# A change to a kernel

A Trainium2 kernel in raw Bass. Each change is traced through the code before it is run; then its result is given, and at the end why.

## The inputs

From the reference program:

~~~python
kernel_name = 'mk_adj_preln_d2_adj_256_403b32'
_drawn_inputs = setup_inputs
def setup_inputs(seed: int = 0):
    np.random.seed(seed)
    _w = jnp.asarray
    def _rec_inputs():
        import jax
        import jax.numpy as jnp
        _gk = jax.random.key(seed)
        x = -0.0005146 + 1 * jax.random.normal(jax.random.fold_in(_gk, 1), (8, 2048, 256), jnp.float32)
        _a = jax.random.bernoulli(jax.random.fold_in(_gk, 2), 0.015625, (8, 2048, 2048))
        _a = jnp.logical_or(_a, jnp.swapaxes(_a, -1, -2))
        _a = jnp.logical_or(_a, jnp.eye(2048, dtype=bool))
        adj = _a.astype(jnp.int32)
        return x, adj
    x, adj = _rec_inputs()
    def _L0_gnn_setup():
        import jax, jax.numpy as jnp
        import numpy as np
        B, N, C, OUT, S = (4, 2048, 256, 256, 25)
        DENSITY = 0.008
        key = jax.random.key(seed)
        kA, kX, kW = jax.random.split(key, 3)
        A = jax.random.bernoulli(kA, DENSITY, (B, N, N)).astype(jnp.int32)
        X = jax.random.normal(kX, (B, N, C), dtype=jnp.float32)
        W = jax.random.normal(kW, (2 * C, OUT), dtype=jnp.float32) * np.float32(1.0 / np.sqrt(2 * C))
        b = jnp.zeros((OUT,), dtype=jnp.float32)
        return {'A': A, 'X': X, 'W': W, 'b': b}
    _L0_gnn_all = _L0_gnn_setup()
    _L0_gnn_in = {k: v for k, v in _L0_gnn_all.items() if k in ('W', 'b', )}
    del _L0_gnn_all
    def _L1_gnn_setup():
        import jax, jax.numpy as jnp
        import numpy as np
        NEG_INF = -1000000000000.0
        ALPHA = 0.2
        key = jax.random.key(seed)
        k1, k2, k3, k4, k5 = jax.random.split(key, 5)
        B, N, Cin, Cout = (8, 2048, 256, 256)
        x = jax.random.normal(k1, (B, N, Cin), dtype=jnp.float32)
        mask = jax.random.randint(k2, (B, N, N), 0, 2, dtype=jnp.int32)
        W = jax.random.normal(k3, (Cout, Cin), dtype=jnp.float32) * Cin ** (-0.5)
        a = jax.random.normal(k4, (2, Cout), dtype=jnp.float32) * Cout ** (-0.5)
        bias = jax.random.normal(k5, (Cout,), dtype=jnp.float32)
        return {'x': x, 'mask': mask, 'W': W, 'a': a, 'bias': bias}
    _L1_gnn_all = _L1_gnn_setup()
    _L1_gnn_in = {k: v for k, v in _L1_gnn_all.items() if k in ('W', 'a', 'bias', )}
    del _L1_gnn_all
    return {
        "x": x,
        "adj": adj,
        "L0_gnn_W": _L0_gnn_in["W"],
        "L0_gnn_b": _L0_gnn_in["b"],
        "L1_gnn_W": _L1_gnn_in["W"],
        "L1_gnn_a": _L1_gnn_in["a"],
        "L1_gnn_bias": _L1_gnn_in["bias"],
    }
def setup_inputs(seed=0):
    import zlib
    import numpy as np
    out = dict(_drawn_inputs(seed))
    spreads = {'L0_gnn_b': (0.0, 0.1)}
    factors = {'L1_gnn_a': 2.941}
    for name, (base, spread) in spreads.items():
        noise = np.random.default_rng([zlib.crc32(name.encode()), seed]).standard_normal(out[name].shape)
        drawn = base * np.exp(spread * noise) if base else spread * noise
        out[name] = jnp.asarray(drawn.astype(out[name].dtype))
    for name, factor in factors.items():
        out[name] = (out[name] * factor).astype(out[name].dtype)
    return out
~~~

## The kernel

This version passes the check below. Parts that the changes do not touch are left out, as marked.

~~~python
from contextlib import ExitStack
import numpy as np
import concourse.bass as bass
from concourse import mybir
ALU = mybir.AluOpType
ACT = mybir.ActivationFunctionType
AX = mybir.AxisListType
BF16 = mybir.dt.bfloat16
F32 = mybir.dt.float32
I32 = mybir.dt.int32
P = 128
B, N, C = 8, 2048, 256
S = 25
T = 4
QR = T * P
ROWS = B * N
QUADS = ROWS // QR
QB = N // QR
NJ = N // P
LAG = QB
AHEAD = QB + 1
TRING = 2 * QB
RING = 2 * QB
GB = 8
NG = N // GB
TOP = 32
HW = C + 4
KC = C // P
EPS = 1e-5
SLOPE = 0.2
BIG = float(2 ** 40)
RISE = 1.0 - SLOPE
FAR = float(2 ** 60)
LONE = BIG - float(np.float32(RISE)) * FAR
PADKEY = -1000.0
BR = N + 1
SW = S
WORD = 2.0 ** 15
TOP_WORD = 2.0 ** 23
C_ID, C_BASE, C_J, C_POW, C_CODE = 0, P, P + NG, P + NG + GB, P + NG + 2 * GB
C_ALL = C_CODE + QUADS
STEPS = {
# ... lines 43 to 51 left out
LAST = QUADS - 1
KNOWN = (QB - 1) * (T // 2)
TASKS = [(LAST - 4, 0, NJ // 2), (LAST - 3, 0, KNOWN), (LAST - 2, 0, KNOWN),
         (LAST - 3, KNOWN, NJ // 2 - KNOWN), (LAST - 1, 0, NJ // 2),
         (LAST - 2, KNOWN, NJ // 2 - KNOWN), (LAST, 0, NJ // 2)]
FINISHED = [LAST - 4, LAST - 3, LAST - 1, LAST - 2, LAST]
TASK_AT = [NJ // 2 * (LAST - 4) + sum(n for _, _, n in TASKS[:k]) for k in range(len(TASKS))]
def shape_constants():
    c = np.zeros((P, C_ALL), np.float32)
    c[:, C_ID:C_ID + P] = np.eye(P)
    c[:, C_BASE:C_BASE + NG] = TOP_WORD + (NG - 1 - np.arange(NG)) * WORD + (2.0 ** GB - 1)
    c[:, C_J:C_J + GB] = np.arange(GB) + (TOP_WORD / WORD - 1) * GB
    c[:, C_POW:C_POW + GB] = 2.0 ** np.arange(GB)
    for q in range(QUADS):
        c[:, C_CODE + q] = BR * (q // QB % (TRING // QB)) + N + 0.25
    return c
class Uses:
    def __init__(self, **per_step):
        self.per_step = per_step
        self.n = 0
    def start(self, s, lo):
        self.n = 0
        for kind, uses in self.per_step.items():
            first, last = STEPS[kind]
            if lo > last:
                self.n = self.n + uses * (last - first + 1)
            elif lo >= first:
                self.n = self.n + (s - first) * uses
    def next(self):
        self.n = self.n + 1
        return self.n
class Count:
    def __init__(self, done=0):
        self.k = done
    def next(self):
        self.k += 1
        return self.k
def bank1_uses():
    return Uses(attend=2, gather=T, project=1)
def bank2_uses():
    return Uses(gather=T, index=2)
def two_layers(nc, x, adj, w0, b0, w1, a1, bias1, consts, out, table, xmid, nmask):
# ... lines 94 to 98 left out
    with ExitStack() as ctx:
        def sb(name, shape, dt):
            return ctx.enter_context(nc.sbuf_tensor(name, shape, dt))
        def psum(name, shape, dt):
            return ctx.enter_context(nc.psum_tensor(name, shape, dt))
        def sem(name):
            return ctx.enter_context(nc.semaphore(name))
# ... lines 106 to 118 left out
        word_base = cst[:, C_BASE:C_BASE + NG]
        near = sb("near", [P, 2, S, C], F32)
        hid = sb("hid", [P, RING * T, HW], F32)
        a2_all = sb("a2_all", [P, RING * QR], F32)
# ... lines 123 to 134 left out
        o_q = sb("o_q", [P, T, C], F32)
        agg = sb("agg", [P, 2, C], F32)
        key = sb("key", [P, 2, NG], F32)
        key2 = sb("key2", [P, 2, NG], F32)
# ... lines 139 to 171 left out
        bank1 = psum("bank1", [P, 512], F32)
        highest = psum("highest", [P, 2 * C], F32)
        bank1_b = bank1[:, :].bitcast(BF16)
        wgt_flat = wgt[:, :, :].rearrange("p a b -> p (a b)")
# ... lines 176 to 180 left out
        bias_p = o_flat.bitcast(BF16)[0:3, 4 * C + 4:6 * C + 6]
        x_first = near[:, 0, 0:NJ, :]
        h_first = near[:, 1, 0:NJ, :]
        near_b = near[:, :, :, :].rearrange("p a k c -> p (a k c)").bitcast(BF16)[:, 0:2 * T * N]
        nm_near = near_b.rearrange("p (t n) -> p t n", n=N)
        nm_adj = adj_i[:, :, :].rearrange("p a n -> p (a n)").bitcast(BF16).rearrange("p (t n) -> p t n", n=N)
# ... lines 187 to 201 left out
        cat_t = h2_t[:, 0, :]
        zeros = agg[0:1, 0, :]
        cst_in, w_in, bias_in = sem("cst_in"), sem("w_in"), sem("bias_in")
        bias_step, bias_made = sem("bias_step"), sem("bias_made")
# ... lines 206 to 211 left out
        near_in = [sem("near_in0"), sem("near_in1")]
# ... lines 213 to 220 left out
        ix_step = sem("ix_step")
        mx_step = sem("mx_step")
        idx_ready = sem("idx_ready")
        nm_made = sem("nm_made")
# ... lines 225 to 251 left out
        def schedule(engine, step):
            edges = sorted({s for first, last in STEPS.values() for s in (max(first, 0), last + 1)})
            for lo, hi in zip(edges, edges[1:]):
                stages = {kind for kind, (first, last) in STEPS.items() if first <= lo <= last}
                if hi - lo == 1:
                    step(lo, lo, stages)
                else:
                    with engine.Fori(lo, hi) as s:
                        step(s, lo, stages)
# ... lines 261 to 278 left out
            def store_table(q):
                sp.wait_ge(h_made, T * (q - QB) + T)
                sp.nop(nofuse=True)
                sp.dma_start(table_quad(q % TRING), x_ln[:, :, :]).then_inc(table_out, 16)
            def load_x_ln(q):
                sp.wait_ge(table_out, 16 * (q - QB))
                sp.nop(nofuse=True)
                sp.dma_start(x_ln[:, :, :], quad(x_r, q)).then_inc(xln_in, 16)
            def load_adj(q, t):
                if not (isinstance(q, int) and q == 0 and t < 2):
                    sp.wait_ge(nm_made, T * q + t - 1)
                    sp.nop(nofuse=True)
                sp.dma_start(adj_i[:, t % 2, :], tile(adj_r, q, t)).then_inc(adj_in[t % 2], 16)
            def turned_masks(a, c):
                if c > 1:
                    sp.wait_ge(pen_made, NJ * a + 2 * c - 2)
                    sp.nop(nofuse=True)
                for t in range(T):
                    sp.dma_start_transpose(nm_c[:, c % 2, :, t * P:(t + 1) * P],
                                           nm_q[:, t, 2 * c * P:2 * (c + 1) * P]).then_inc(nm_c_in[c % 2], 16)
# ... lines 299 to 363 left out
            def attended(a):
                n = LAST - 4 + FINISHED.index(a)
                sp.wait_ge(out_made, n + 2)
                sp.dma_start(quad(out_r, a), o_q[:, :, :]).then_inc(out_out, 16)
                sp.wait_ge(out_out, 16 * (n + 1))
# ... lines 369 to 395 left out
        def _(pool):
# ... lines 397 to 430 left out
            def step(s, lo, stages):
# ... lines 432 to 435 left out
                for t in range(T):
# ... lines 437 to 440 left out
                    for k in range(S):
                        attention(s, stages, t, k)
                        pool.indirect_dma_start(
                            out=near[:, t % 2, k, :], out_offset=None, in_=table,
                            in_offset=bass.IndirectOffsetOnAxis(ap=idx[:, t, k:k + 1], axis=0),
                        ).then_inc(near_in[t % 2], 16)
# ... lines 447 to 449 left out
        def _(act):
# ... lines 451 to 457 left out
            def setup_weights():
# ... lines 459 to 472 left out
                ins.then_inc(set_act, 1)
            def index_masks(q, pair, first, places=(0, 1)):
                for u in places:
                    t = 2 * pair + u
                    act.wait_ge(adj_in[u], 16 * (2 * q + pair + 1))
                    if not (first and pair == 0):
                        act.wait_ge(nm_out[u], 16 * (2 * q + pair))
                        act.wait_ge(packed, 2 * q + pair)
                    by_tile = adj_i[:, u, :].rearrange("p (q r t) -> p q t r", q=QB, t=T)
                    nc.scalar.activation(nm_t[:, u, :].rearrange("p (q t r) -> p q t r", q=QB, t=T), by_tile,
                                         ACT.Relu, bias=BIG_B, scale=-BIG).then_inc(nm_made, 1)
                for u in places:
                    t = 2 * pair + u
                    act.wait_ge(nm_made, T * q + t + 1)
                    act.dma_start(tile(nmask, q, t), nm_t[:, u, :]).then_inc(nm_out[u], 16)
            def normalise(q, first_col, src, dst, ready, made):
                act.wait_ge(ready, q + 1)
                for t in range(T):
                    c = first_col + t
                    nc.scalar.activation(dst[:, t, :], src[:, t, :], ACT.Relu, bias=shift[:, c:c + 1],
                                         scale=rstd[:, c:c + 1]).then_inc(made, 1)
            def project(q, normalised=h2_q, between=lambda: None):
                normalise(q, T, x1_q, normalised, ln2_ready, h2_made)
                act.wait_ge(proj_pe, 2 * q + 1)
                nc.scalar.activation(h2_t[:, :, :], acc[:, 0:KC, :], ACT.Copy).then_inc(h2t_made, 1)
                between()
                act.wait_ge(b1_full, b1.next())
                nc.scalar.activation(a2_all[:, bass.ds((q % RING) * QR, QR)], bank1[:, :], ACT.Copy
                                     ).then_inc(b1_free, 1)
            def hidden(q):
                act.wait_ge(proj_pe, 2 * q + 2)
                nc.scalar.activation(hid[:, bass.ds((q % RING) * T, T), 1:C + 3], acc[:, :, 0:C + 2], ACT.Copy
                                     ).then_inc(hid_made, 1)
            def leaky(h, j, row, rises):
                act.wait_ge(wgt_made, h + 1)
                nc.scalar.activation(pen[:, j % 2, :], row, ACT.Relu, bias=rises[:, j:j + 1], scale=RISE
                                     ).then_inc(lin_made, 1)
            def weights(h, j, slopes):
                act.wait_ge(wgt_used, h + 1)
                act.wait_ge(pen_made, h + 1)
                nc.scalar.activation(wgt_part(j), pen[:, j % 2, :], ACT.Exp, bias=slopes[:, j:j + 1]
                                     ).then_inc(wgt_made, 1)
            def rising_part(a, j):
                c = j // 2
                act.wait_ge(nm_c_in[c % 2], 16 * T * (NJ // 4 * a + c // 2 + 1))
                leaky(NJ * a + j, j, a1_b[:, :], a2_rise)
            def chunk(a, c):
                for j in (2 * c, 2 * c + 1):
                    weights(NJ * a + j, j, a2_slope)
                    if j + 2 < NJ:
                        rising_part(a, j + 2)
            def row_scores(to):
                act.wait_ge(b1_full, b1.next())
                nc.scalar.activation(to, bank1[:, :], ACT.Copy).then_inc(b1_free, 1)
            def row_maxima(to, read=lambda: None):
                act.wait_ge(b1_full, b1.next())
                read()
                nc.scalar.activation(to, bank1_b[0:3, 0:QR], ACT.Copy).then_inc(b1_free, 1)
            def maxima_read():
                act.sem_inc(rows_read, 1)
            def task_setup(k):
                row_scores(a1_rows[k % 3])
                row_maxima(m_rows[k % 3], maxima_read)
            def task_part(k, i):
                rises = rise_last if k > 0 else a2_rise
                j = 2 * TASKS[k][1] + i
                leaky(2 * TASK_AT[k] + i, j, a1_rows[k % 3], rises)
            def task_starts(k, i):
                if i == 0:
                    act.wait_ge(b1_free, b1.n + 1)
                    if k == 1:
                        act.wait_ge(cols_made, 1)
                task_part(k, i)
            def rescaling(i):
                act.wait_ge(dist_made, i + 1)
                nc.scalar.activation(scale_p[:, i, :], scale_p[:, i, :], ACT.Exp).then_inc(scale_made, 1)
# ... lines 549 to 586 left out
            def cat_copy():
                act.wait_ge(b1_full, b1.next())
                nc.scalar.activation(cat_t, bank1[:, :], ACT.Copy).then_inc(b1_free, 1)
            def step(s, lo, stages):
                b1.start(s, lo)
                a = s - LAG
                def attended(c):
                    if "attend" in stages:
                        chunk(a, c)
                def gathered():
                    if "gather" in stages:
                        cat_copy()
# ... lines 599 to 608 left out
                if "index" in stages:
                    index_masks(s + 1, 0, False)
                if "table_rows" in stages:
                    normalise(s, 0, x_ln, x_ln, ln1_ready, h_made)
# ... lines 613 to 620 left out
                if "index" in stages:
                    index_masks(s + 1, 1, False, (0,))
                for c in range(1, 8):
                    attended(c)
                    if "index" in stages and c == 1:
                        index_masks(s + 1, 1, False, (1,))
                    if c in (3, 7):
                        gathered()
# ... lines 629 to 631 left out
            BIG_B = big_c[:, :]
# ... lines 633 to 635 left out
            for t in range(NJ):
                nc.scalar.activation(h_first[:, t, :], x_first[:, t, :], ACT.Relu, bias=shift[:, t:t + 1],
                                     scale=rstd[:, t:t + 1]).then_inc(first_made, 1)
            index_masks(0, 1, True)
            normalise(0, 0, x_ln, x_ln, ln1_ready, h_made)
            setup_weights()
            schedule(act, step)
            b1.start(LAST, LAST)
            last_quad()
        @block.vector
        def _(dve):
            b2 = bank2_uses()
            nc.vector.memset(agg[:, 0, :], 0.0).then_inc(set_done, 1)
            nc.vector.memset(ones_f[:, :], 1.0).then_inc(set_done, 1)
            nc.vector.memset(big_c[:, :], BIG).then_inc(set_done, 1)
            nc.vector.memset(ones_b[:, :], 1.0)
            nc.vector.memset(hid[:, :, 0:1], 1.0)
            nc.vector.memset(bias_3[:, 2 * C:2 * C + 2], 0.0)
            dve.wait_ge(cst_in, 16)
            nc.vector.tensor_copy(pow_i[:, :], cst[:, C_POW:C_POW + GB]).then_inc(set_done, 1)
            dve.wait_ge(set_done, 4)
            dve.sem_inc(agg_made, 2)
            dve.sem_inc(b2_free, 1)
            dve.sem_inc(out_made, 1)
            def statistics(cols, sources, ready, arrived=lambda c: None):
                lo, hi = cols
                chain, cnt = ln_step, Count()
                for c, src in sources:
                    arrived(c)
                    ins = nc.vector.bn_stats(stat[:, c, :], src)
                ins.then_inc(chain, 1)
                dve.wait_ge(chain, cnt.next())
                for c, _ in sources:
                    ins = nc.vector.bn_aggr(mv[:, c, :], stat[:, c, :])
                ins.then_inc(chain, 1)
                dve.wait_ge(chain, cnt.next())
                v, y, n = var[:, lo:hi], rstd[:, lo:hi], nwt[:, lo:hi]
                nc.vector.tensor_scalar(v, mv[:, lo:hi, 1], EPS, None, ALU.add).then_inc(chain, 1)
                dve.wait_ge(chain, cnt.next())
                nc.vector.tensor_scalar(rsq_i[:, lo:hi], v.bitcast(I32), 1, None, ALU.arith_shift_right
                                        ).then_inc(chain, 1)
                dve.wait_ge(chain, cnt.next())
                nc.vector.tensor_scalar(y.bitcast(I32), rsq_i[:, lo:hi], -1.0, float(0x5F3759DF), ALU.mult, ALU.add
                                        ).then_inc(chain, 1)
                dve.wait_ge(chain, cnt.next())
                for _ in range(3):
                    nc.vector.tensor_tensor(n, y, y, ALU.mult).then_inc(chain, 1)
                    dve.wait_ge(chain, cnt.next())
                    nc.vector.scalar_tensor_tensor(n, n, -0.5, v, ALU.mult, ALU.mult).then_inc(chain, 1)
                    dve.wait_ge(chain, cnt.next())
                    nc.vector.scalar_tensor_tensor(y, n, 1.5, y, ALU.add, ALU.mult).then_inc(chain, 1)
                    dve.wait_ge(chain, cnt.next())
                nc.vector.scalar_tensor_tensor(shift[:, lo:hi], mv[:, lo:hi, 0], -1.0, y, ALU.mult, ALU.mult
                                               ).then_inc(ready, 1)
                dve.sem_clear(chain)
            def bias_parts():
                cnt = Count()
                dve.wait_ge(bias_in, 96)
                for r in range(3):
                    nc.vector.tensor_copy(bias_p[:, :], bias_3[:, :]).then_inc(bias_step, 1)
                    dve.wait_ge(bias_step, cnt.next())
                    if r == 0:
                        nc.vector.tensor_scalar(bias_rows[:, :], bias_p[:, :], cst[0:3, 0:1], None, ALU.mult
                                                ).then_inc(bias_step, 1)
                    else:
                        nc.vector.scalar_tensor_tensor(bias_rows[:, :], bias_p[:, :], cst[0:3, r:r + 1], bias_rows[:, :],
                                                       ALU.mult, ALU.add).then_inc(bias_step, 1)
                    rows_n = cnt.next()
                    if r < 2:
                        nc.vector.tensor_tensor(bias_3[:, :], bias_3[:, :], bias_p[:, :], ALU.subtract
                                                ).then_inc(bias_step, 1)
                        dve.wait_ge(bias_step, cnt.next())
                    dve.wait_ge(bias_step, rows_n)
                dve.sem_inc(bias_made, 1)
            def table_alone():
                dve.wait_ge(xln_in, 16)
                dve.wait_ge(first_made, NJ)
                statistics((0, T), [(t, x_ln[:, t, :]) for t in range(T)], ln1_ready)
            def statistics_of_step(s, stages):
                dve.wait_ge(x1_made, T * s + T)
                if "table" in stages:
                    dve.wait_ge(xln_in, 16 * (s + 2))
                    cols, src = (0, 2 * T), [(t, x_ln[:, t, :]) for t in range(T)]
                else:
                    cols, src = (T, 2 * T), []
                src = src + [(T + t, x1_q[:, t, :]) for t in range(T)]
                statistics(cols, src, ln2_ready)
                if "table" in stages:
                    dve.wait_ge(ln2_ready, s + 1)
                    dve.sem_inc(ln1_ready, 1)
            def top_rounds(src, ix_n, between=lambda r: None):
                for r in range(TOP // 8):
                    seen = []
                    for u in range(2):
                        if r > 0:
                            dve.wait_ge(ix_step, gone[u])
                        nc.vector.max(top[:, u, 8 * r:8 * r + 8], src[:, u, :]).then_inc(ix_step, 1)
                        seen.append(ix_n.next())
                    gone = []
                    if r < TOP // 8 - 1:
                        for u in range(2):
                            dve.wait_ge(ix_step, seen[u])
                            nc.vector.match_replace(src[:, u, :], top[:, u, 8 * r:8 * r + 8], src[:, u, :], PADKEY
                                                    ).then_inc(ix_step, 1)
                            gone.append(ix_n.next())
                        between(r)
                dve.wait_ge(ix_step, seen[1])
            def index_words(q, pair):
                words = bank1[:, :].rearrange("p (u g) -> p u g", u=2)
                b2.next()
                dve.wait_ge(packed, 2 * q + pair + 1)
                base = word_base.unsqueeze(1).to_broadcast([P, 2, NG])
                nc.vector.scalar_tensor_tensor(key2[:, :, :], words, -(2.0 ** GB - 1.5), base, ALU.is_gt, ALU.mult
                                               ).then_inc(ix_step, 1)
                dve.wait_ge(ix_step, 1)
                nc.vector.tensor_tensor(key[:, :, :], key2[:, :, :], words, ALU.add).then_inc(b2_free, 1)
                nc.vector.tensor_copy(code[:, :], cst[:, bass.ds(q + C_CODE, 1)]).then_inc(ix_step, 1)
            def index_rounds(ix_n, between, first=lambda r: None, second=lambda r: None):
                dve.wait_ge(ix_step, 2)
                top_rounds(key, ix_n, first)
                words = TOP + SW
                picked = top[:, :, :].rearrange("p u k -> p (u k)")[:, 0:words].unsqueeze(2)
                picked_i = picked.bitcast(I32).to_broadcast([P, words, GB])
                picked = picked.to_broadcast([P, words, GB])
                powers = pow_i[:, :].unsqueeze(1).to_broadcast([P, words, GB])
                place = cst[:, C_J:C_J + GB].unsqueeze(1).to_broadcast([P, words, GB])
                flat = lambda x: x.rearrange("p u g -> p (u g)")[:, 0:words * GB]
                by_word = lambda x: x.rearrange("p (k j) -> p k j", j=GB)
                nc.vector.tensor_tensor(by_word(bits[:, 0:words * GB]), picked_i, powers,
                                        ALU.bitwise_and).then_inc(ix_step, 1)
                ix_n.next()
                nc.vector.scalar_tensor_tensor(by_word(flat(key2[:, :, :])), picked, GB / WORD, place,
                                               ALU.mult, ALU.subtract).then_inc(ix_step, 1)
                dve.wait_ge(ix_step, ix_n.next())
                nc.vector.scalar_tensor_tensor(flat(key[:, :, :]), bits[:, 0:words * GB], 0.0, flat(key2[:, :, :]),
                                               ALU.is_gt, ALU.mult).then_inc(ix_step, 1)
                between()
                dve.wait_ge(ix_step, ix_n.next())
                top_rounds(key[:, :, 0:SW * GB], ix_n, second)
            def index_write(pair, ix_n):
                nc.vector.tensor_scalar(idx[:, 2 * pair:2 * pair + 2, :], top[:, :, :], -1.0, code[:, 0:1],
                                        ALU.mult, ALU.add).then_inc(idx_ready, 1)
                dve.sem_clear(ix_step)
            def index_rest(pair, between):
                ix_n = Count(2)
                index_rounds(ix_n, between)
                index_write(pair, ix_n)
            def maximum(s, t):
                dve.wait_ge(near_in[t % 2], 16 * S * (2 * s + t // 2 + 1))
                pair = lambda k: near[:, t % 2, k:k + 2, :].rearrange("p a c -> p (a c)")
                mx_n = Count()
                nc.vector.tensor_tensor(highest[:, :], pair(0), pair(2), ALU.max).then_inc(mx_step, 1)
                for k in range(4, S - 1, 2):
                    dve.wait_ge(mx_step, mx_n.next())
                    nc.vector.tensor_tensor(highest[:, :], pair(k), highest[:, :], ALU.max).then_inc(mx_step, 1)
                dve.wait_ge(mx_step, mx_n.next())
                nc.vector.tensor_tensor(agg[:, t % 2, :], near[:, t % 2, S - 1, :], highest[:, 0:C], ALU.max
                                        ).then_inc(mx_step, 1)
                dve.wait_ge(mx_step, mx_n.next())
                nc.vector.tensor_tensor(agg[:, t % 2, :], agg[:, t % 2, :], highest[:, C:2 * C], ALU.max).then_inc(agg_made, 1)
                dve.sem_clear(mx_step)
            def residual0(s, t, lo):
                if t == 0:
                    dve.wait_ge(x_in, 16 * (s + 1))
                    dve.wait_ge(h_in, 16 * (s + 1))
                    if lo > 0:
                        dve.wait_ge(h2_made, T * s)
                b2.next()
                dve.wait_ge(b2_full, T * s + t + 1)
                nc.vector.scalar_tensor_tensor(x1_q[:, t, :], bank1[:, 0:C], 0.0, x_q[:, t, :], ALU.max, ALU.add
                                               ).then_inc(b2_free, 1)
                dve.wait_ge(b2_free, b2.n + 1)
                dve.sem_inc(x1_made, 1)
            def largest(scores, non_edges, scratch, tiles, as_n, to=amax):
                for t in tiles:
                    nc.vector.tensor_tensor_reduce(
                        out=scratch, in0=scores, in1=non_edges[:, t, :], scale=1.0,
                        scalar=-3.0e38, op0=ALU.subtract, op1=ALU.max, accum_out=to[:, t:t + 1]
                        ).then_inc(as_step, 1)
                    dve.wait_ge(as_step, as_n.next())
            def column_scores(a, lo=0, hi=NJ, slopes=a2_slope, rises=a2_rise):
                batch = (a % RING) // QB
                scores = hid[:, bass.ds(batch * NJ + lo, hi - lo), C + 2]
                nc.vector.tensor_scalar(slopes[:, lo:hi], scores, SLOPE, None, ALU.mult)
                return nc.vector.tensor_scalar(rises[:, lo:hi], scores, RISE, None, ALU.mult)
            def attend_setup(a, lo):
                as_n = Count()
                dve.wait_ge(nm_in, 16 * (a + 1))
                dve.wait_ge(a2_made, a + 1)
                dve.nop(nofuse=True)
                largest(a2_row, nm_q, junk, range(T), as_n)
                dve.wait_ge(hid_made, a + LAG)
                column_scores(a)
                row_setup(a, diag, as_n, lambda: None)
            def row_setup(a, diagonals, as_n, between, amax=amax[:, :], nmax=nmax[:, :]):
                nc.vector.tensor_copy(a1_c[:, :], hid[:, bass.ds((a % RING) * T, T), C + 1]).then_inc(as_step, 1)
                as_n.next()
                nc.vector.tensor_scalar(lone[:, :], amax, -BIG / 2, None, ALU.is_lt).then_inc(as_step, 1)
                lone_n = as_n.next()
                nc.vector.scalar_tensor_tensor(cmax[:, :], amax, -BIG / 2, amax, ALU.is_ge, ALU.mult
                                               ).then_inc(as_step, 1)
                as_n.next()
                dve.wait_ge(as_step, lone_n)
                nc.vector.scalar_tensor_tensor(a1_p[:, :], lone[:, :], FAR, a1_c[:, :], ALU.mult, ALU.add
                                               ).then_inc(as_step, 1)
                dve.wait_ge(as_step, as_n.next())
                nc.vector.tensor_tensor(diagonals, ident.unsqueeze(1).to_broadcast([P, T, P]),
                                        a1_p[:, :].unsqueeze(2).to_broadcast([P, T, P]), ALU.mult
                                        ).then_inc(diag_made, 1)
                nc.vector.tensor_tensor(rest[:, :], a1_c[:, :], cmax[:, :], ALU.add).then_inc(as_step, 1)
                between()
                dve.wait_ge(as_step, as_n.next())
                nc.vector.scalar_tensor_tensor(rmax[:, :], rest[:, :], SLOPE, rest[:, :], ALU.mult, ALU.max
                                               ).then_inc(as_step, 1)
                dve.wait_ge(as_step, as_n.next())
                nc.vector.scalar_tensor_tensor(rest[:, :], a1_c[:, :], SLOPE, rmax[:, :], ALU.mult, ALU.subtract
                                               ).then_inc(as_step, 1)
                dve.wait_ge(as_step, as_n.next())
                nc.vector.scalar_tensor_tensor(nmax, lone[:, :], LONE, rest[:, :], ALU.mult, ALU.add
                                               ).then_inc(as_step, 1)
                dve.wait_ge(as_step, as_n.next())
                nc.vector.tensor_copy(m_c[:, :, 0], nmax).then_inc(as_step, 1)
                dve.wait_ge(as_step, as_n.next())
                nc.vector.tensor_tensor(rest[:, :], nmax, m_c[:, :, 0], ALU.subtract).then_inc(as_step, 1)
                dve.wait_ge(as_step, as_n.next())
                nc.vector.tensor_copy(m_c[:, :, 1], rest[:, :]).then_inc(as_step, 1)
                dve.wait_ge(as_step, as_n.next())
                nc.vector.tensor_tensor(m_c[:, :, 2], rest[:, :], m_c[:, :, 1], ALU.subtract).then_inc(m_made, 1)
                dve.sem_clear(as_step)
            def attend_end(a, k=None):
                af_n = Count()
                h = NJ * (a + 1) if k is None else 2 * (TASK_AT[k] + TASKS[k][2])
                n = a if k is None else LAST - 4 + FINISHED.index(a)
                dve.wait_ge(wgt_used, h + 4)
                dve.wait_ge(x1_in, 16 * (n + 1))
                nc.vector.reciprocal(rden[:, :], acc[:, :, 0]).then_inc(af_step, 1)
                dve.wait_ge(af_step, af_n.next())
                for t in range(T):
                    ins = nc.vector.scalar_tensor_tensor(o_q[:, t, :], acc[:, t, 1:C + 1], rden[:, t:t + 1],
                                                         o_q[:, t, :], ALU.mult, ALU.add)
                ins.then_inc(out_made, 1)
                if k is not None:
                    dve.wait_ge(out_made, n + 2)
                    dve.sem_inc(acc_read, 1)
                dve.sem_clear(af_step)
            def keep_part(k):
                i = TASKS[k][0] - (LAST - 3)
                dve.wait_ge(wgt_used, 2 * (TASK_AT[k] + TASKS[k][2]) + 4)
                nc.vector.tensor_copy(sum_p[:, i, :], acc[:, :, 0])
                nc.vector.tensor_copy(part[TASKS[k][0]][:, :, :], acc[:, :, 1:C + 1]).then_inc(acc_read, 1)
            def join_parts(k):
                af_n = Count()
                a = TASKS[k][0]
                i = a - (LAST - 3)
                sums = part[a]
                dve.wait_ge(wgt_used, 2 * (TASK_AT[k] + TASKS[k][2]) + 4)
                dve.wait_ge(scale_made, i + 1)
                dve.wait_ge(x1_in, 16 * (LAST - 3 + FINISHED.index(a)))
                nc.vector.tensor_tensor(sum_p[:, i, :], sum_p[:, i, :], scale_p[:, i, :], ALU.mult
                                        ).then_inc(af_step, 1)
                dve.wait_ge(af_step, af_n.next())
                nc.vector.tensor_tensor(sum_p[:, i, :], sum_p[:, i, :], acc[:, :, 0], ALU.add).then_inc(af_step, 1)
                sums_n = af_n.next()
                for t in range(T):
                    ins = nc.vector.scalar_tensor_tensor(sums[:, t, :], sums[:, t, :], scale_p[:, i, t:t + 1],
                                                         acc[:, t, 1:C + 1], ALU.mult, ALU.add)
                ins.then_inc(acc_read, 1)
                dve.wait_ge(af_step, sums_n)
                nc.vector.reciprocal(rden[:, :], sum_p[:, i, :]).then_inc(af_step, 1)
                dve.wait_ge(af_step, af_n.next())
                dve.wait_ge(acc_read, k + 1)
                for t in range(T):
                    ins = nc.vector.scalar_tensor_tensor(o_q[:, t, :], sums[:, t, :], rden[:, t:t + 1],
                                                         o_q[:, t, :], ALU.mult, ALU.add)
                ins.then_inc(out_made, 1)
                dve.sem_clear(af_step)
            def last_quad():
                n0 = KNOWN * 2 * P
                first = LAST - 3
                diagonals = diag_last.rearrange("p (t c) -> p t c", t=T)
                def largest_known(a, tiles, as_n):
                    largest(a2_of(a)[:, 0:n0], nm_of[a][:, :, 0:n0], junk_last[:, 0:n0], tiles, as_n,
                            amax_q[:, a - first, :])
                def largest_whole(a, tiles, as_n):
                    largest(a2_of(a), nm_of[a], junk_last, tiles, as_n, amax_q[:, a - first, :])
                def largest_all(a, as_n):
                    largest(a2_of(a)[:, n0:N], nm_of[a][:, :, n0:N], junk_last[:, n0:N], range(T), as_n, rest)
                    so_far = amax_q[:, a - first, :]
                    nc.vector.tensor_tensor(so_far, so_far, rest[:, :], ALU.max).then_inc(as_step, 1)
                    dve.wait_ge(as_step, as_n.next())
                def setup(k, as_n, between=lambda: None, nmax=nmax[:, :]):
                    a = TASKS[k][0]
                    dve.wait_ge(rows_read, k)
                    row_setup(a, diagonals, as_n, between, amax_q[:, a - first, :], nmax)
                def distance(i):
                    dist = scale_p[:, i, :]
                    nc.vector.tensor_tensor(dist, nmax[:, :], nmax_p[:, i, :], ALU.subtract).then_inc(af_step, 1)
                    dve.wait_ge(af_step, 1)
                    nc.vector.scalar_tensor_tensor(dist, dist, -1.0, dist, ALU.mult, ALU.min).then_inc(dist_made, 1)
                    dve.sem_clear(af_step)
                maximum(LAST, 0)
                for u in range(2):
                    dve.wait_ge(nm_out[u], 16 * 2 * QUADS)
                dve.wait_ge(packed, 2 * QUADS)
                dve.wait_ge(table_out, 16 * (QUADS - QB))
                as_n = Count()
                dve.wait_ge(nm_in, 16 * (LAST - 3))
                dve.wait_ge(hid_made, LAST - 3)
                largest(a2_of(LAST - 4), nm_of[LAST - 4], junk_last, range(T), as_n)
                column_scores(LAST - 4)
                row_setup(LAST - 4, diagonals, as_n, lambda: None)
                residual0(LAST, 0, LAST)
                maximum(LAST, 1)
                as_n = Count()
                dve.wait_ge(hid_made, LAST)
                dve.wait_ge(nm_adj_in, 16)
# ... lines 952 to 958 left out
                attend_end(LAST - 4, 0)
                as_n = Count()
                dve.wait_ge(nm_in, 16 * (LAST - 2))
                largest_known(first + 1, (0, 1), as_n)
# ... lines 963 to 967 left out
                setup(2, as_n, nmax=nmax_p[:, 1, :])
                as_n = Count()
                dve.wait_ge(a2_made, LAST - 3)
                largest_all(first, as_n)
# ... lines 972 to 974 left out
                distance(0)
                as_n = Count()
                dve.wait_ge(nm_near_in, 32)
                largest_whole(LAST - 1, (0, 1), as_n)
# ... lines 979 to 981 left out
                join_parts(3)
                as_n = Count()
                largest_all(first + 1, as_n)
                setup(5, as_n)
                distance(1)
                as_n = Count()
                largest_whole(LAST, (0, 1), as_n)
                largest_whole(LAST, (2, 3), as_n)
# ... lines 990 to 993 left out
            def step(s, lo, stages):
                b2.start(s, lo)
                a = s - LAG
                def gathered(t):
                    if "gather" in stages:
                        maximum(s, t)
                def finished(t):
                    if "gather" in stages:
                        residual0(s, t, lo)
                def selected(pair, between):
                    if "index" in stages:
                        index_words(s + 1, pair)
                        index_rest(pair, between)
                    else:
                        between()
                def third_tile():
                    finished(1)
                    gathered(2)
# ... lines 1012 to 1043 left out
        def _(pe):
            b1, b2 = bank1_uses(), bank2_uses()
            def bank_free():
                pe.wait_ge(b1_free, b1.n + 1)
                pe.wait_ge(b2_free, b2.n + 1)
            def setup_weights():
# ... lines 1050 to 1073 left out
                pe.sem_inc(wgt_used, 4)
            def index_prep(q, pair):
                pe.wait_ge(nm_made, T * q + 2 * pair + 2)
                bank_free()
                b2.next()
                members = nm_t[:, :, :].rearrange("p u (q t g h) -> p (u q) t g h", q=QB, t=T, h=GB // T)
                words = bank1[:, :].rearrange("p (b g) -> p b g", b=2 * QB)
                for k in range(GB):
                    mm = nc.tensor.matmul(words, bit_w[:, k, :], members[:, :, k % T, :, k // T],
                                          start=(k == 0), stop=(k == GB - 1))
                mm.then_inc(packed, 1)
            def layer0(s, t):
# ... lines 1086 to 1092 left out
                for k in range(KC):
                    mm = nc.tensor.transpose(bank1[:, (KC + k) * P:(KC + k + 1) * P], agg[:, t % 2, k * P:(k + 1) * P],
                                             ident)
                mm.then_inc(b1_full, 1)
                pe.wait_ge(b1_free, b1.n + 1)
                b2.next()
                for k in range(2 * KC):
                    nc.tensor.matmul(bank1[:, 0:C], cat_t[:, k * P:(k + 1) * P], w0_sb[:, k, :],
                                     start=(k == 0), stop=False)
                nc.tensor.matmul(bank1[:, 0:C], ones_b[:, :], bias_rows[:, 0:C], start=False, stop=True
                                 ).then_inc(b2_full, 1)
            def project(q, normalised=h2_q, before=lambda: None, after=lambda: None):
# ... lines 1105 to 1110 left out
                before()
                pe.wait_ge(h2t_made, q + 1)
                bank_free()
                b1.next()
                for k in range(KC):
                    mm = nc.tensor.matmul(bank1[:, :], wa2_b[:, k, :], h2_t[:, k, :], start=(k == 0),
                                          stop=(k == KC - 1))
                mm.then_inc(b1_full, 1)
                after()
                for t in range(T):
                    for k in range(KC):
                        nc.tensor.matmul(acc[:, t, 0:C + 2], h2_t[:, k, t * P:(t + 1) * P], w1_t[:, k, :],
                                         start=(k == 0), stop=False)
                    mm = nc.tensor.matmul(acc[:, t, 0:C + 2], ones_b[:, :], bias_rows[:, C:2 * C + 2], start=False,
                                          stop=True)
                mm.then_inc(proj_pe, 1)
            def row_scores(n, diagonals):
                pe.wait_ge(diag_made, n + 1)
                bank_free()
                b1.next()
                nc.tensor.matmul(bank1[:, :], ones_f[:, :], diagonals, start=True, stop=True).then_inc(b1_full, 1)
            def row_maxima(n):
                pe.wait_ge(m_made, n + 1)
                bank_free()
                b1.next()
                for t in range(T):
                    mm = nc.tensor.transpose(bank1_b[0:3, t * P:(t + 1) * P], m_c[:, t, :], ident_b[:, :])
                mm.then_inc(b1_full, 1)
            def penalty(h, j, maxima, non_edges):
                i = j % 2
                pe.wait_ge(lin_made, h + 1)
                nc.tensor.matmul(pen[:, i, :], ones_b[:, :], maxima, start=False, stop=False, skip_group_check=True)
                for t in range(T):
                    mm = nc.tensor.matmul(pen[:, i, t * P:(t + 1) * P], non_edges[:, t, j * P:(j + 1) * P],
                                          neg_ident[:, :], start=False, stop=(t == T - 1), skip_group_check=True)
                mm.then_inc(pen_made, 1)
            def penalty_turned(a, j):
                i = j % 2
                pe.wait_ge(lin_made, NJ * a + j + 1)
                nc.tensor.matmul(pen[:, i, :], ones_b[:, :], m_r[:, :], start=False, stop=False, skip_group_check=True)
                nc.tensor.matmul(pen[:, i, :], neg_ident[:, :], nm_c[:, j // 2 % 2, i, :], start=False, stop=True,
                                 skip_group_check=True).then_inc(pen_made, 1)
            def products(a, j, first, last):
                batch = (a % RING) // QB
                for t in range(T):
                    mm = nc.tensor.matmul(
                        acc[:, t, 0:C + 1], wgt_part(j)[:, t * P:(t + 1) * P],
                        hid[:, bass.ds(batch * NJ + j, 1), 0:C + 1].rearrange("p a c -> p (a c)"),
                        start=first, stop=last, skip_group_check=True)
                mm.then_inc(wgt_used, 1)
            def attend_setup(a):
                row_scores(a, lin[:, 0, :])
                row_maxima(a)
                pe.wait_ge(b1_free, b1.n + 1)
                for j in range(2):
                    penalty_turned(a, j)
            def chunk(a, c):
                for j in (2 * c, 2 * c + 1):
                    pe.wait_ge(wgt_made, NJ * a + j + 3)
                    if j == 0:
                        pe.wait_ge(out_made, a + 1)
                    products(a, j, j == 0, j == NJ - 1)
                    if j + 2 < NJ:
                        penalty_turned(a, j + 2)
            def last_quad():
                setups = LAST - 4
                def task_setup(k):
                    row_scores(setups + k, diag_last)
                    row_maxima(setups + k)
                def task_part(k, i):
                    penalty(2 * TASK_AT[k] + i, 2 * TASKS[k][1] + i, m_rows[k % 3], nm_of[TASKS[k][0]])
                def task_starts(k, i):
                    if i == 0:
                        pe.wait_ge(b1_free, b1.n + 1)
                    task_part(k, i)
                project(LAST - 1)
                task_setup(0)
                layer0(LAST, 0)
                task_starts(0, 0)
                task_starts(0, 1)
                for k in range(len(TASKS)):
                    a, first, count = TASKS[k]
                    for c in range(count):
                        if (k, c) == (3, 0):
                            task_setup(4)
                        if (k, c) == (5, 0):
                            row_maxima(setups + 6)
                        for i in range(2):
                            pe.wait_ge(wgt_made, 2 * (TASK_AT[k] + c) + i + 3)
                            if i == 0:
                                if (k, c) == (0, 0):
                                    pe.wait_ge(out_made, LAST - 3)
                                elif (k, c) == (2, 0):
                                    pe.wait_ge(hid_made, QUADS)
                                elif c == 0:
                                    pe.wait_ge(acc_read, k)
                            products(a, 2 * (first + c) + i, (c, i) == (0, 0), (c, i) == (count - 1, 1))
                            if c + 1 < count:
                                task_part(k, 2 * (c + 1) + i)
                            elif k + 1 < len(TASKS) and k != 1:
                                task_starts(k + 1, i)
                        for n, at in (1, (0, 4)), (3, (2, 2)), (5, (4, 3)), (6, (4, 7)):
                            if (k, c) == at:
                                row_scores(setups + n, diag_last)
                        for n, at in (1, (0, 5)), (3, (2, 3)), (5, (4, 4)):
                            if (k, c) == at:
                                row_maxima(setups + n)
                        if (k, c) in ((0, 1), (0, 6), (1, 2)):
                            layer0(LAST, 1 + ((0, 1), (0, 6), (1, 2)).index((k, c)))
                    if k == 1:
                        pe.wait_ge(acc_read, 2)
                        project(LAST, x_q, lambda: task_setup(2), lambda: [task_starts(2, i) for i in range(2)])
            def step(s, lo, stages):
                b1.start(s, lo)
                b2.start(s, lo)
                a = s - LAG
                def gathered(t):
                    if "gather" in stages:
                        layer0(s, t)
                if "project" in stages:
                    project(s - 1)
                gathered(0)
                if "attend" in stages:
                    attend_setup(a)
                if "index" in stages:
                    index_prep(s + 1, 0)
                gathered(1)
                for c in range(8):
                    if "attend" in stages:
                        chunk(a, c)
                    if c == 3:
                        gathered(2)
                    if "index" in stages and c == 3:
                        index_prep(s + 1, 1)
                    if c == 7:
                        gathered(3)
            b1.start(-1, -1)
            b2.start(-1, -1)
            pe.wait_ge(set_act, 1)
            index_prep(0, 0)
            index_prep(0, 1)
            setup_weights()
            schedule(pe, step)
            b1.start(LAST, LAST)
            b2.start(LAST, LAST)
            last_quad()
_INS = ["x", "adj", "L0_gnn_W", "L0_gnn_b", "L1_gnn_W", "L1_gnn_a", "L1_gnn_bias"]
def kernel(**inputs):
    import concourse.bacc as _bacc
    from concourse.bass_utils import run_bass_kernel_spmd as _run
    nc = _bacc.Bacc("TRN2", target_bir_lowering=False, num_devices=1)
    arrays, args = {}, []
    laid_out = [(name, np.ascontiguousarray(inputs[name])) for name in _INS] + [("consts", shape_constants())]
    for name, a in laid_out:
        arrays[f"in_{name}_dram"] = a
        args.append(nc.dram_tensor(f"in_{name}_dram", a.shape, mybir.dt.from_np(a.dtype), kind="ExternalInput").ap())
    out = nc.dram_tensor("out_0_dram", (B, N, C), F32, kind="ExternalOutput").ap()
    table = nc.dram_tensor("table_dram", (TRING // QB * BR, C), F32, kind="Internal").ap()
    xmid = nc.dram_tensor("xmid_dram", (ROWS, C), F32, kind="Internal").ap()
    nmask = nc.dram_tensor("nmask_dram", (ROWS, N), BF16, kind="Internal").ap()
    two_layers(nc, *args, out, table, xmid, nmask)
    r = _run(nc, [arrays], core_ids=[0])
    return r.results[0]["out_0_dram"]
~~~

## The check

Each version is built for the chip and then run in the instruction-level simulator with its race detector on. The run must end, and the outputs must be finite and agree with the reference within bounds. A version can fail by a data race, a semaphore race, a deadlock, NaN or inf, wrong values, a read of memory that it has not written, or a refusal by the build. The simulator fills memory that was never written with NaN and refuses most reads of bytes that still belong to an earlier tile. The race detector takes semaphore waits and drains, with what follows from them, as order. Queue order serves between TensorE's matmuls and transposes, except in the row-tile case below; on another engine it does not order a compute instruction's write after an earlier compute instruction's read, whatever the distance. It also counts as data races, when nothing orders them, two engines on one PSUM bank and 32-partition quadrant, reads included; two matmuls from different row tiles of one tiling mode into one bank and quadrant; and two Pool instructions in which different Q7 cores both read or both write the same 16 partitions, the cores being counted from each operand's start partition. A wait on an engine's compute instruction covers its earlier compute instructions. Most reads of SBUF or PSUM bytes last written under another tensor's name are refused, padding included.

## Change 1, to the kernel above

~~~diff
--- before.py
+++ after.py
@@ -783,17 +783,11 @@
             def maximum(s, t):
                 dve.wait_ge(near_in[t % 2], 16 * S * (2 * s + t // 2 + 1))
                 pair = lambda k: near[:, t % 2, k:k + 2, :].rearrange("p a c -> p (a c)")
-                mx_n = Count()
-                nc.vector.tensor_tensor(highest[:, :], pair(0), pair(2), ALU.max).then_inc(mx_step, 1)
+                nc.vector.tensor_tensor(highest[:, :], pair(0), pair(2), ALU.max)
                 for k in range(4, S - 1, 2):
-                    dve.wait_ge(mx_step, mx_n.next())
-                    nc.vector.tensor_tensor(highest[:, :], pair(k), highest[:, :], ALU.max).then_inc(mx_step, 1)
-                dve.wait_ge(mx_step, mx_n.next())
-                nc.vector.tensor_tensor(agg[:, t % 2, :], near[:, t % 2, S - 1, :], highest[:, 0:C], ALU.max
-                                        ).then_inc(mx_step, 1)
-                dve.wait_ge(mx_step, mx_n.next())
+                    nc.vector.tensor_tensor(highest[:, :], pair(k), highest[:, :], ALU.max)
+                nc.vector.tensor_tensor(agg[:, t % 2, :], near[:, t % 2, S - 1, :], highest[:, 0:C], ALU.max)
                 nc.vector.tensor_tensor(agg[:, t % 2, :], agg[:, t % 2, :], highest[:, C:2 * C], ALU.max).then_inc(agg_made, 1)
-                dve.sem_clear(mx_step)
             def residual0(s, t, lo):
                 if t == 0:
                     dve.wait_ge(x_in, 16 * (s + 1))
~~~

### Trace

1. The diff has one hunk, in `maximum(s, t)` on the Vector engine.
 - The first `tensor_tensor` into `highest` (PSUM, [P, 512] F32, one 2 KiB bank) loses `.then_inc(mx_step, 1)`.
 - The loop `for k in range(4, S - 1, 2)` loses its wait and its increment.
 - The write of `agg[:, t % 2, :]` from `near[:, t % 2, S - 1, :]` and `highest[:, 0:C]` loses the wait before it and its increment.
 - The last `tensor_tensor`, in place on `agg`, loses its wait and keeps `.then_inc(agg_made, 1)`.
 - `dve.sem_clear(mx_step)` goes, and with it `mx_n = Count()`.

2. Is `mx_step` left half used? Before the change, with S = 25, k runs 4, 6, ..., 22, which is ten trips. The increments were 1 + 10 + 1 = 12, the waits had values 1 to 12, and then came the clear. All of them go together. In the printed lines no other wait or increment names `mx_step`; only its declaration stays. No count is left dangling.

3. Do the operands stay legal? `pair(k)` reads near slots k and k+1, 512 floats. For k = 22 these are slots 22 and 23, and slot 24 is read alone. Each instruction has at most one PSUM input (`highest`), and its writes are F32. The shapes do not change, and the values in program order are the same maximum over 25 rows.

4. What orders the first two instructions now? Trip s = 0, t = 0: `dve.wait_ge(near_in[0], 16 * 25 * 1)` is a wait for 400. Instruction I0 writes `highest[:, 0:512]` from `pair(0)` and `pair(2)`. The next, I1 (k = 4), reads `highest[:, :]` and writes it again. Between them there is no wait, no drain and no other instruction. I1 reads what I0 writes on the same Vector queue.

5. Does queue order on the Vector engine carry that read after write? The Trainium skill's VectorE page states that the DRAIN after each op does not make a same-engine read-after-write safe: with no semaphore between two consecutive DVE ops, the tail of a just-written tile was read stale. The measured case there is SBUF. Among compute instructions the check grants queue order only to TensorE's matmuls and transposes, except in the row-tile case, and takes semaphore waits and drains as order for the rest. It says of another engine that queue order does not order a write after an earlier read, whatever the distance. That covers a further pair: I1 reads `highest`, then I2 (k = 6) writes the same bytes with no wait between.

6. Middle trip, k = 12: this instruction reads `highest` written at k = 10 and overwrites bytes that k = 10 also read. Neither access has a semaphore that was waited on. Last trip, k = 22: the same holds, and then the write of `agg[:, t % 2, :]` reads `highest[:, 0:C]` with no wait after k = 22. The final instruction reads `agg[:, t % 2, :]`, written by the instruction directly before it, and reads `highest[:, C:2 * C]`.

7. Could in-place elementwise streaming remove the hazard, since each element is read at its own position? An access in I1 at element e follows I0's write of e by about one instruction of 512 elements. This may leave the values right in a simulator that applies instructions in order. It is not a wait, though, and a detector that works by order rather than by timing sees none between the two.

8. Does some other wait fall inside the chain? `near_in` is waited on before I0 only. `agg_made` is incremented on the last instruction only, and the PE side uses it as the completion signal of agg. A wait on an engine's compute instruction covers its earlier compute instructions, so PE's transposes of `agg` are ordered after the whole chain. Cross-engine use is therefore closed; the pairs within the chain are not.

9. Do the next calls add anything? `maximum(s, 1)` starts with I0 writing `highest` while the last instruction of `maximum(s, 0)` read it. The body of `residual0`, called between in `last_quad`, ends with `dve.wait_ge(b2_free, b2.n + 1)`, on a later Vector instruction, and covers that pair there. In `step` the order of calls is partly left out. This pair is not needed for the verdict.

10. Deadlock? Only waits on a semaphore that nothing else uses were removed, so every remaining wait keeps its incrementer. NaN? `near` is still waited on in full. The build has nothing new to refuse.

11. Weighing: the pairs inside `maximum` occur on every gather, from the first call at s = 0, t = 0, whatever the schedule. Wrong values are possible on the chip but less certain in an ordered simulation, and they would come after the detector's report. The forecast is a data race on `highest` between consecutive Vector instructions, met first at k = 4, with `agg` after it.

Verdict before the run: it fails with a data race (chance of passing: 4 in 100).

### Result

The version failed with a data race.

~~~text
RaceCondition: Single-core race (core 0)
READ(highest) without proper synchronization with prior op WRITE(highest) which is DVE instruction #152, but this READ is only synchronized with DVE instructions through #150.
Prior Instruction I-5726 : DVE TensorTensor wait:S[near_in0]>=400 out=[dt.float32@highest_set:[[512, 128], [1, 512]]] in=[dt.float32@near_set:[[12800, 128], [1, 512]], dt.float32@near_set+512:[[12800, 128], [1, 512]]] op=AluOpType.max 
Current Instruction I-5727 : DVE TensorTensor out=[dt.float32@highest_set:[[512, 128], [1, 512]]] in=[dt.float32@near_set+1024:[[12800, 128], [1, 512]], dt.float32@highest_set:[[512, 128], [1, 512]]] op=AluOpType.max 
~~~

## Trying a fix

Step 4 found this: #152 is the `pair(0)`, `pair(2)` write of `highest` after the 400 wait; the unnumbered READ, I-5727, is k = 4 (`near_set+1024`), ordered only through #150. One `reduce_max` over all 25 slots removes every dependent pair without restoring `mx_step`.

~~~diff
--- before.py
+++ after.py
@@ -783,10 +783,6 @@
             def maximum(s, t):
                 dve.wait_ge(near_in[t % 2], 16 * S * (2 * s + t // 2 + 1))
-                pair = lambda k: near[:, t % 2, k:k + 2, :].rearrange("p a c -> p (a c)")
-                nc.vector.tensor_tensor(highest[:, :], pair(0), pair(2), ALU.max)
-                for k in range(4, S - 1, 2):
-                    nc.vector.tensor_tensor(highest[:, :], pair(k), highest[:, :], ALU.max)
-                nc.vector.tensor_tensor(agg[:, t % 2, :], near[:, t % 2, S - 1, :], highest[:, 0:C], ALU.max)
-                nc.vector.tensor_tensor(agg[:, t % 2, :], agg[:, t % 2, :], highest[:, C:2 * C], ALU.max).then_inc(agg_made, 1)
+                by_column = near[:, t % 2, :, :].rearrange("p k c -> p c k")
+                nc.vector.reduce_max(agg[:, t % 2, :], by_column, axis=AX.X).then_inc(agg_made, 1)
             def residual0(s, t, lo):
                 if t == 0:
~~~

The reduction reads only `near`, already awaited in full, and writes `agg` once, so no chain through `highest` or `agg` remains. Its 256 results are the same maxima over 25 values, and `agg_made` still rises once per tile. The risks are the call's acceptance of the permuted three-dimensional input and some other Vector pair that relied on the removed `mx_step` waits; the printed chains have waits of their own, so a pass is likely. Chance of passing: 83 in 100.

The patched version passed the check.

The pass confirms that one `reduce_max` over the 25 slots gives accepted values and that no remaining pair needed the `mx_step` waits; the patched version was not run on a chip. The patch cures the fault by removing the chain, and adds no wait. It gives up the pairwise `tensor_tensor` form and the use of `highest` here, and leaves `mx_step` without a printed use. The printed code shows no other place to mend.

## Why change 1 failed

The deciding rule is the check's: order comes from semaphore waits and drains, with what follows from them, and among compute instructions queue order serves only between TensorE's matmuls and transposes, except in the row-tile case. Before the change, an `mx_step` increment on each write but the last and a wait before the next instruction, at 1 to 12, ordered every link of the chain, `agg` included.

The Trainium skill's VectorE page says that the DRAIN does not make a same-engine read-after-write safe. Its stale cases are a [P, 1] scalar operand and the tail of a tile just written. Here each instruction reads, element by element, what an earlier one wrote. The failing version was not run on a chip, so whether its values would go wrong there is open.

The trace in hindsight. The forecast was right, and by the right cause. Steps 4 and 5 decided it. Recounted: ten loop trips, 12 increments, 12 waits and a first wait of 400 all hold.

Step 8 rests partly on left-out lines: no wait on `agg_made` is printed. Step 9 is wrong in a detail: `residual0` ends with `dve.sem_inc(x1_made, 1)`, directly after the wait on `b2_free`, and the cover it names still holds. It leaves the calls in `step` open, and the failing run does not settle them; in the patched version `maximum` no longer touches `highest`, so that pair is gone. The report settles step 7: in-place streaming gives no order that the detector accepts. The `agg` pair that step 6 adds is gone too, since the patched version writes `agg` once per call and does not read it back there.

To carry over. When semaphores are removed from a chain of Vector instructions that read and rewrite one buffer, check each pair in which one writes bytes that the other reads or writes, adjacent or not, for a wait or a drain between them that covers the earlier instruction, since queue order on that engine does not count. An in-place elementwise pattern is no substitute under this check. Where the waits are to stay out, the links need drains, or the chain itself can go, for example into one reduction.
